# A change to a kernel

A Trainium2 kernel in Tile. Each change is traced through the code before it is run; then its result is given, and at the end why.

## The inputs

From the reference program:

~~~python
kernel_name = 'mk_adaln_d2_jaxref_r8_4f40ed'
~~~

The reference program's inputs, by name, type and shape:

~~~text
L0_attn_x: float32 [16, 512, 128]
L0_attn_w_attn: float32 [128, 384]
L0_attn_w_proj: float32 [128, 128]
L0_ffn_W_r: float32 [128, 128]
L0_ffn_W_k: float32 [128, 128]
L0_ffn_W_v: float32 [128, 128]
L0_ffn_mu_r: float32 [128]
L0_ffn_mu_k: float32 [128]
L0_c: float32 [16, 128]
L0_wmod: float32 [128, 768]
L1_attn_Wq: float32 [128, 128]
L1_attn_Wk: float32 [128, 128]
L1_attn_Wv: float32 [128, 128]
L1_attn_Wg: float32 [128, 128]
L1_attn_Wo: float32 [128, 128]
L1_attn_gn_w: float32 [128]
L1_attn_gn_b: float32 [128]
L1_ffn_Wqkv: float32 [384, 128]
L1_ffn_bqkv: float32 [384]
L1_ffn_Wo: float32 [128, 128]
L1_ffn_bo: float32 [128]
L1_ffn_g1: float32 [128]
L1_ffn_be1: float32 [128]
L1_ffn_g2: float32 [128]
L1_ffn_be2: float32 [128]
L1_ffn_Wg: float32 [8, 128]
L1_ffn_W1: float32 [8, 128, 512]
L1_ffn_b1: float32 [8, 512]
L1_ffn_W2: float32 [8, 512, 128]
L1_ffn_b2: float32 [8, 128]
L1_c: float32 [16, 128]
L1_wmod: float32 [128, 768]
~~~

## The kernel

This version passes the check below. Parts that the changes do not touch are left out, as marked.

~~~python
import math
from contextlib import ExitStack
from itertools import chain as chain_of, repeat
import numpy as np
import concourse.bass as bass
import concourse.tile as tile
from concourse import mybir
from concourse._compat import with_exitstack
from concourse.masks import make_identity
F32 = mybir.dt.float32
BF16 = mybir.dt.bfloat16
U32, I32 = mybir.dt.uint32, mybir.dt.int32
# ... lines 13 to 15 left out
P = 128
B, T, C = 16, 512, 128
NH, HD = 16, 8
MH, MD = 4, 32
NE, DF = 8, 512
NFC = DF // P
NBLK = 16
CH = 32
NCH = T // CH
NG = T // P
NC = P // CH
HV = HD + 1
RG, RH = 4, 4
GRP = 8
# ... lines 30 to 35 stand in the diff
ND = P // DUO
LN_EPS = 1e-5
DEN_EPS = 1e-6
NEG = -1e30
TS = 2 * P
REGION = B * T + TS
SPARE = NE * REGION
ROUTED = [2] * (NBLK // 2 - 1) + [1, 1]
PICKS = [0, 1] + [4] * (NBLK // 2 - 3) + [2, 0]
MOST, MOST_G = max(PICKS), 4 * max(ROUTED)
NPAIR = B * T // TS - sum(PICKS)
# ... lines 47 to 53 stand in the diff
NVEC = 12
NMOD = 7
NGATE = NMOD - 1
A_C0, A_WMOD0, A_ATTN, A_PROJ, A_R, A_K, A_V, A_END = np.cumsum(
    [0, B, 6 * C, 3 * C, C, C, C, C]
).tolist()
B_C1, B_WMOD1, B_Q, B_K, B_V, B_G, B_O, B_QKV, B_O2, B_GATE, B_END = np.cumsum(
    [0, B, 6 * C, C, C, C, C, C, 3 * C, C, NE]
# ... lines 62 to 72 stand in the diff
    f32 = np.float32
    c = np.zeros((P, K_END), f32)
    r = np.arange(P)
    c[:, K_BLK : K_BLK + P] = r[:, None] // HD == r[None, :] // HD
    c[:, K_OWN : K_OWN + RH * HV] = r[:, None] % RH == np.arange(RH * HV)[None, :] // HV
    c[:, K_HEAD : K_HEAD + RH] = r[:, None] % RH == np.arange(RH)[None, :]
    c[:, K_CAUSAL : K_CAUSAL + CH] = r[:, None] % CH <= np.arange(CH)[None, :]
    c[:, K_RANK : K_RANK + NE] = NE - np.arange(NE, dtype=f32)
    same = r[:, None] % DUO // B == r[None, :] % DUO // B
    c[:, K_MASK : K_MASK + P] = np.where(same, f32(0.0), f32(NEG))
    time = np.arange(T).reshape(NC, NG, CH).transpose(1, 0, 2).ravel()
    inv_freq = f32(1.0) / f32(10000.0) ** (np.arange(0, HD, 2, dtype=f32) / f32(HD))
    freqs = inv_freq[r % (RH * HD) // RH % (HD // 2)][:, None] * time.astype(f32)[None, :]
    head = r // (RH * HD) * RH + r % RH
    gamma = 1.0 - 2.0 ** (-5.0 - head.astype(np.float64))
    decay = gamma[:, None] ** (time.astype(np.float64) - T // 2)[None, :]
    for a, by in enumerate((decay * HD**-0.5, 1.0 / decay)):
        c[:, K_COS + a * T : K_COS + (a + 1) * T] = np.cos(freqs) * by
# ... lines 91 to 97 stand in the diff
    c[:, K_REG : K_REG + NE] = REGION * np.arange(NE)
# ... lines 99 to 104 stand in the diff
class Chain:
    def __init__(self, steps, ready, rank, of=None):
        self.steps, self.ready, self.rank, self.of = steps, ready, rank, of
        self.next, self.parts, self.ended = "", 0, False
    def start(self, until):
        at = self.ready
        for part in self.next.split("|"):
# ... lines 112 to 118 stand in the diff
    while True:
        while len(whole) < width and (steps := next(chains, None)) is not None:
            chain = Chain(steps, max(begin, free), rank(count))
            count += 1
            whole.append(chain)
            running.append(chain)
            begin = chain.ready + next(apart)
        if not running:
            return
        first = min(running, key=lambda chain: (chain.start(until), chain.rank))
        start, ends = first.start(until), [first.ready]
        for part in first.next.split("|"):
            if part:
# ... lines 132 to 137 stand in the diff
        took = next(first.steps, None)
        if took is None:
            running.remove(first)
            if first in whole:
                first.ended = True
                while whole and whole[0].ended:
                    free = max(free, whole.pop(0).ready)
            elif first.of is not None:
                first.of.parts -= 1
                first.of.ready = max(first.of.ready, first.ready)
                if first.of.parts == 0:
                    running.append(first.of)
        elif isinstance(took, Begun):
            running += [Chain(steps, first.ready, first.rank) for steps in took]
        elif isinstance(took, str):
            first.next = took
        else:
            first.parts = len(took)
            running.remove(first)
            running += [Chain(steps, first.ready, first.rank, first) for steps in took]
@with_exitstack
def tile_adaln(ctx: ExitStack, tc: tile.TileContext, x, wa, wb, vec, wex, const, out):
    nc = tc.nc
    mm = nc.tensor.matmul
    tt, ts = nc.vector.tensor_tensor, nc.vector.tensor_scalar
    stt = nc.vector.scalar_tensor_tensor
    cp = ctx.enter_context(tc.tile_pool(name="const", bufs=1))
    dp = ctx.enter_context(tc.tile_pool(name="dram", bufs=1, space=bass.MemoryType.DRAM))
    token_rows = dp.tile([B * T, R_LOG], F32, name="token_rows")
    sorted_rows = dp.tile([SPARE + TS, R_END], F32, name="sorted_rows")
    mod_rows = dp.tile([B, NMOD * C], F32, name="mod_rows")
    blocks = ExitStack()
    ap = blocks.enter_context(tc.tile_pool(name="causal", bufs=1))
    wa_sb = ap.tile([P, A_END], F32, name="wa_sb")
    trig = ap.tile([P, K_END - K_COS], F32, name="trig")
    vec_sb = cp.tile([P, NVEC], F32, name="vec_sb")
    con = cp.tile([P, K_COS], F32, name="con")
    wb_sb = cp.tile([P, B_END], F32, name="wb_sb")
    nc.scalar.dma_start(out=wa_sb, in_=wa)
    nc.scalar.dma_start(out=con, in_=const[:, 0:K_COS])
    nc.scalar.dma_start(out=trig, in_=const[:, K_COS:])
    nc.scalar.dma_start(out=vec_sb, in_=vec)
    nc.scalar.dma_start(out=wb_sb, in_=wb)
    wk = blocks.enter_context(tc.tile_pool(name="work", bufs=1))
    rp = blocks.enter_context(tc.tile_pool(name="rec", bufs=1))
    p1 = blocks.enter_context(tc.tile_pool(name="ps1", bufs=1, space=bass.MemoryType.PSUM))
    def bank_at(n):
        return p1.tile([P, T], F32, tag=f"bank{n}", name="bank")
# ... lines 186 to 189 left out
    def own(b, shape, tag, bufs=1):
        return wk.tile(shape, F32, tag=f"{tag}{b % WIDTH}", name=tag, bufs=bufs)
    def of_set(a, shape, tag):
        return wk.tile(shape, F32, tag=f"{tag}_{a}", name=tag, bufs=1)
    def work(tag, b, bufs=1):
        return own(b, [P, T], tag, bufs)
    free_values, free_sets = list(range(NVAL)), list(range(NATT))
    free_banks = list(range(NBANK))
    def taken(free):
        yield ""
        while not free:
            yield "D0.5"
        return free.pop(0)
    held = {}
    def banks(n):
        yield ""
        while len(free_banks) < n:
            yield "D0.5"
        got = []
        for _ in range(n):
            at = free_banks.pop(0)
            t = bank_at(at)
            held[id(t)] = (at, t)
            got.append(t)
# ... lines 214 to 217 left out
    def back(*tiles):
        for t in tiles:
            free_banks.append(held.pop(id(t))[0])
# ... lines 221 to 225 left out
    def wcol(sb, at, n=C):
        return sb[:, at : at + n]
# ... lines 228 to 233 left out
    blk = wcol(con, K_BLK)
    own_head = wcol(con, K_OWN, RH * HV)
    causal = wcol(con, K_CAUSAL, CH)
    mask = wcol(con, K_MASK)
# ... lines 238 to 246 left out
    tt(cen, ident, avg, ALU.subtract)
# ... lines 248 to 251 left out
    for n in range(NVAL):
        t = rp.tile([P, NCH, RH, RG * HV], F32, name=f"v_heads{n}")
        nc.gpsimd.memset(t, 0.0)
        v_heads.append(t)
        t = rp.tile([P, NG, 2, NH * HV], F32, name=f"v_chunks{n}")
        nc.vector.memset(t, 0.0)
        v_chunks.append(t)
        t = rp.tile([P, NG, NH, HV], F32, name=f"values{n}")
        nc.gpsimd.memset(t, 1.0)
        values.append(t)
        v_rows.append(dp.tile([CH, NCH, NH * HV], F32, name=f"v_rows{n}"))
    for n in range(NATT):
        t = rp.tile([P, RG, RH * HV, NCH], F32, name=f"states{n}")
        nc.gpsimd.memset(t, 0.0)
        states.append(t)
# ... lines 267 to 270 left out
    ts(wrot_v[:, :, 0:half], wqk[:, :, half:], -1.0, None, ALU.mult)
# ... lines 272 to 277 left out
    ts(cen_h, blk, -1.0 / HD, None, ALU.mult)
    tt(cen_h, cen_h, ident, ALU.add)
# ... lines 280 to 285 left out
    ts(omu, mu, -1.0, 1.0, ALU.mult, ALU.add)
    def modulation(sb, at_c, at_w, name):
        ct = sb[:, at_c : at_c + B]
        sg = cp.tile([P, B], F32, name=name + "_sg")
        nc.scalar.activation(sg, ct, AF.Sigmoid)
        tt(sg, sg, ct, ALU.mult)
        ps = next_bank()
        for i in range(6):
            mm(
                ps[:, i * B : (i + 1) * B],
# ... lines 296 to 300 left out
        m = cp.tile([P, 6, B], F32, name=name)
        nc.vector.tensor_copy(m.rearrange("p i b -> p (i b)"), ps[:, : 6 * B])
        for i in (1, 4):
            ts(m[:, i, :], m[:, i, :], 1.0, None, ALU.add)
        for i in (2, 5):
            g = m[:, i, :]
            sign = cp.tile([P, B], F32, name=f"{name}_s{i}")
            ts(sign, g, 0.0, 2.0, ALU.is_ge, ALU.mult)
            ts(sign, sign, -1.0, None, ALU.add)
            size = cp.tile([P, B], F32, name=f"{name}_a{i}")
            stt(size, g, -1.0, g, ALU.mult, ALU.max)
            stt(g, size, 0.25, sign, ALU.max, ALU.mult)
# ... lines 313 to 315 left out
    gbe2 = cp.tile([P, B], F32, name="gbe2")
    ts(gbe2, mod1[:, 5, :], v(V_BE2), None, ALU.mult)
    gg2 = cp.tile([P, B], F32, name="gg2")
    ts(gg2, mod1[:, 5, :], v(V_G2), None, ALU.mult)
    shift = cp.tile([P, B], F32, name="shift")
    ts(shift, mod1[:, 3, :], v(V_BO), None, ALU.add)
    of_entry = (mod0[:, 2], mod0[:, 5], mod1[:, 2], gbe2, mod1[:, 4], shift, gg2)
    for n0, tag in ((0, "q"), (4, "k")):
        ps = next_bank()
        some = of_entry[n0 : n0 + 4]
        for n, m in enumerate(some):
            nc.tensor.transpose(ps[0:B, n * C : (n + 1) * C], m, ident)
        width = len(some) * C
        mod_sb = work(tag, WIDTH - 1)[0:B, 0:width]
        nc.vector.tensor_copy(mod_sb, ps[0:B, 0:width])
        nc.sync.dma_start(out=mod_rows[:, n0 * C : n0 * C + width], in_=mod_sb)
    gain = cp.tile([P, C], F32, name="gain")
    for n in range(GRP):
        nc.sync.dma_start(out=gain[n * B : (n + 1) * B], in_=mod_rows[:, NGATE * C :])
    wend = ap.tile([P, 3, C], F32, name="wend")
    nc.vector.tensor_copy(wend[:, 0], wcol(wa_sb, A_PROJ))
    ts(wend[:, 1], wcol(wa_sb, A_V), 0.5, None, ALU.mult)
    ts(wend[:, 2], wcol(wb_sb, B_O), 0.5, None, ALU.mult)
    def apart(group, inst):
        tc.declare_no_dep(inst, group=group, reason="rows of different tokens")
        tc.add_to_no_dep_group(group, inst)
    def normed(b, xn):
# ... lines 343 to 354 left out
        for g in range(NG):
            ts(
# ... lines 357 to 360 left out
                ALU.subtract,
                ALU.mult,
            )
    def turned(xn, b, m, i, dst, parts):
        ps = yield from bank()
        yield "P0.9"
        for g in range(NG):
            nc.tensor.transpose(parts(ps)[:, g], xn[:, g, :], ident)
# ... lines 369 to 373 left out
    def norm(b, m, i, dst, parts):
        xn = groups(work("q", b))
        yield from normed(b, xn)
        yield from turned(xn, b, m, i, dst, parts)
    by_time = token_rows.rearrange("(g p s) k -> s p g k", s=B, p=P)
# ... lines 379 to 401 left out
    def spread_values(b, h, wv, a):
        vt, vh, vc, vr = values[a], v_heads[a], v_chunks[a], v_rows[a]
# ... lines 404 to 412 left out
        rows = vt.rearrange("p g n k -> p g (n k)")
# ... lines 414 to 416 left out
        for c in range(NC):
            at = slice(c * CH, (c + 1) * CH)
# ... lines 419 to 435 left out
    def attended(b, own_values, q, k):
# ... lines 437 to 440 left out
        def states_before():
# ... lines 442 to 450 left out
            for g in range(NG):
                yield "P0.35"
                for r in range(RG):
                    for n in range(2):
                        rows = slice(n * 64, (n + 1) * 64)
# ... lines 456 to 486 left out
        def copied(n, sums):
            yield "G1.5" if n else "A1.4"
            for r in range(n, RG, 2):
                rows = slice(r * 32, (r + 1) * 32)
                copy = nc.gpsimd.tensor_copy if n else nc.scalar.copy
                copy(state[rows, r], sums[rows])
        def within_chunks():
# ... lines 494 to 509 left out
            for rr in range(2):
                s_ps = yield from banks(2)
                yield "P1.4"
                for n in range(NG):
                    for c in range(NC):
                        for r in range(2):
                            rows = slice((2 * rr + r) * 32, (2 * rr + r + 1) * 32)
                            at = at_chunk(n * NC + c)
# ... lines 518 to 537 left out
            while not past:
                yield "D0.1"
            o_ps.extend((yield from banks(2)))
            for r in range(RG):
                while len(past) <= r // 2:
                    yield "D0.1"
# ... lines 544 to 571 left out
        free_values.append(own_values)
        free_sets.append(own_set)
        return o_ps, [o[:, 0 : 2 * NH * HV].rearrange("p (n k) -> p n k", k=HV) for o in o_ps]
    def closed(b, y, w, finish):
# ... lines 576 to 579 left out
        yt = work("h", b)
# ... lines 581 to 584 left out
        yield "V0.8"
        xb = X[b].rearrange("p g c -> p (g c)")
        tt(xb, xb, pr, ALU.add)
        back(pr)
    def linear_attention(b):
# ... lines 590 to 594 left out
        h = work("h", b)
        yield from norm(b, mod0, 0, h, spread)
        own_values = yield from taken(free_values)
        qk = [work(tag, b) for tag in "qk"]
# ... lines 599 to 604 left out
        def positive(a, ps):
            yield "A1.3"
# ... lines 607 to 609 left out
            yield "V0.7"
# ... lines 611 to 618 left out
        y = work("q", b)
        for a, o in enumerate(halves):
            yield "V1.0"
            rd = own(b, [P, 2 * NH], "rd", bufs=2)
            ts(rd, o[:, :, HD], DEN_EPS, None, ALU.add)
            nc.vector.reciprocal(rd, rd)
            tt(
                y[:, a * 2 * C : (a + 1) * 2 * C].rearrange("p (n d) -> p n d", d=HD),
                o[:, :, 0:HD],
                rd.unsqueeze(2).to_broadcast([P, 2 * NH, HD]),
# ... lines 629 to 637 left out
    def channel_mix(b, w):
        hs = work("h", b)
        yield from norm(b, mod0, 3, hs, groups)
        yield "G1.1"
        late = work("th", b)
        nc.scalar.mul(late[:, 0:1], hs[:, 0:1], -1.0)
        nc.gpsimd.tensor_tensor(late[:, 1:T], hs[:, 0 : T - 1], hs[:, 1:T], ALU.subtract)
        xk, xr = work("k", b), work("q", b)
        for n, t in ((1, xk), (0, xr)):
            yield "V0.7"
# ... lines 648 to 652 left out
        yield "A1.9"
        th = work("th", b)
        nc.scalar.activation(th, r_ps, AF.Tanh, scale=0.5)
        ka = work("h", b)
# ... lines 657 to 662 left out
        yield "V0.8"
# ... lines 664 to 668 left out
    def retention(b, w):
        h = work("h", b)
# ... lines 671 to 677 left out
        def queries_and_keys():
            for a in range(2):
# ... lines 680 to 684 left out
                while len(qk) < a:
                    yield "D0.1"
                yield "V1.4"
                t, rot = work("qk"[a], b), work("th", b)
                tt(t, ps, wcol(trig, a * T, T), ALU.mult)
                tt(rot, rot_ps, wcol(trig, K_SIN - K_COS + a * T, T), ALU.mult)
                back(ps, rot_ps)
                yield Begun([summed(a, t, rot)]) if a == 0 else [summed(a, t, rot)]
# ... lines 693 to 703 left out
        gate = work("th", b)
        nc.scalar.activation(gate, g_ps, AF.Tanh, scale=0.5)
        yield "V0.8"
# ... lines 707 to 709 left out
        y = work("q", b)
        def head_norm(a, o):
            yield "A0.4"
            yv = y[:, a * 2 * C : (a + 1) * 2 * C].rearrange("p (n d) -> p n d", d=HD)
            rd = own(b, [P, 2 * NH], "rd", bufs=2)
            nc.scalar.activation(yv, o[:, :, 0:HD], AF.Square)
            yield "V0.4"
# ... lines 717 to 719 left out
            yield "V0.6"
            nc.vector.reciprocal(rd, rd)
            tt(yv, o[:, :, 0:HD], rd.unsqueeze(2).to_broadcast([P, 2 * NH, HD]), ALU.mult)
            back(o_ps[a])
        yield [head_norm(a, o) for a, o in enumerate(halves)]
        def finish(yt, y_ps):
# ... lines 726 to 728 left out
            yield "V0.7"
            tt(yt, yt, gate, ALU.mult)
# ... lines 731 to 736 left out
    CE = C + NE
    w_end = cp.tile([P, 2, CE], F32, name="w_end")
    b_qkv = cp.tile([P, 3], F32, name="b_qkv")
    def router_weights():
        yield "V0.4"
        ts(wg, wcol(wb_sb, B_GATE, NE), v(V_G1), None, ALU.mult)
        nc.vector.tensor_copy(tri, wcol(con, K_TRI))
# ... lines 744 to 746 left out
        mm(
            wg_ps[:, NE : 2 * NE],
            lhsT=v(V_BE1).to_broadcast([P, P]),
# ... lines 750 to 753 left out
        yield "V0.2"
        nc.vector.tensor_copy(wgc.rearrange("p a e -> p (a e)"), wg_ps[:, 0 : 2 * NE])
        back(wg_ps)
        yield "V0.8"
# ... lines 758 to 763 left out
        yield "V0.3"
# ... lines 765 to 771 left out
                rhs=v(V_BO),
                start=True,
                stop=True,
            )
        yield "V0.5"
        nc.vector.tensor_copy(w_end[:, 0, C:CE], wo_ps[:, C:CE])
        tt(b_qkv, vec_sb[:, V_BQ : V_BQ + 3], bo_ps[:, 0:3], ALU.subtract)
        back(wo_ps, bo_ps)
    def both_layers(b):
        w = yield from linear_attention(b)
        yield from channel_mix(b, w)
        yield from retention(b, w)
        yield "G1.3"
        res, xn = work("k", b), groups(work("q", b))
        nc.gpsimd.tensor_tensor(
            groups(res), X[b], w[:, 3].unsqueeze(1).to_broadcast([P, NG, C]), ALU.add
        )
        nc.sync.dma_start(out=by_time[b, :, :, R_RES:R_X], in_=groups(res))
        yield from normed(b, xn)
        for n, op in ((4, ALU.mult), (5, ALU.add)):
            yield "G1.3"
            nc.gpsimd.tensor_tensor(xn, xn, w[:, n : n + 1].to_broadcast([P, NG, C]), op)
        nc.sync.dma_start(out=by_time[b, :, :, R_X:R_LOG], in_=xn)
        if b == 4:
            yield from router_weights()
    queued((both_layers(b) for b in range(B)), repeat(SPACE), WIDTH)
    blocks.close()
    wk = ctx.enter_context(tc.tile_pool(name="work2", bufs=2))
    tp = ctx.enter_context(tc.tile_pool(name="tiles", bufs=1))
    p1 = ctx.enter_context(tc.tile_pool(name="ps1b", bufs=1, space=bass.MemoryType.PSUM))
    free_banks[:] = range(8)
    free_k, free_att = [0, 1], [0, 1]
    free_tiles, free_w, free_in, free_hid = (list(range(n)) for n in (NTILE, NW, NIN, NHID))
    def work(tag, bufs=2):
        return wk.tile([P, T], F32, tag=tag, name=tag, bufs=bufs)
    def small(shape, tag, dtype=F32, bufs=2):
        return wk.tile(shape, dtype, tag=tag, name=tag, bufs=bufs)
    def table(shape, name, dtype=F32):
        return wk.tile(shape, dtype, name=name, bufs=1)
    by_group = token_rows.rearrange("(g p) k -> p g k", p=P)
    out_rows = out.rearrange("b t c -> (b t) c")
    count = table([P, NE], "count")
    nc.vector.tensor_copy(count, wcol(con, K_REG, NE))
    keeps = {}
    for n in sorted(set(ROUTED)):
# ... lines 817 to 829 stand in the diff
        nc.gpsimd.memset(t, 0.0)
        k_own.append(t)
        t = wk.tile([P, 4 * MH, ND, DUO], F32, name=f"att_own{n}", bufs=1)
        nc.vector.memset(t, 0.0)
        att_own.append(t)
    for n in range(NROW):
        t = wk.tile([P, 4, R_END], F32, name=f"rows{n}", bufs=1)
        rows_of.append(t)
    def duos(t):
# ... lines 839 to 854 stand in the diff
        for g in range(4):
            nc.tensor.transpose(groups(h_ps)[:, g, :], row[:, g, R_X:R_LOG], ident)
        yield "A0.6"
        h = work("hb", 3)
        nc.scalar.copy(h, h_ps)
# ... lines 860 to 864 left out
        q = work("q")
# ... lines 866 to 871 left out
        def keys(odd, step):
            yield step
            for n in range(odd, MH, 2):
                rows = slice(n * MD, (n + 1) * MD)
                src = duos(qk_ps[1])[rows]
                if odd:
                    ts(ko[rows, :, n], src, b_qkv[rows, 1:2], None, ALU.add)
                else:
                    nc.scalar.activation(
                        ko[rows, :, n], src, AF.Identity, bias=b_qkv[rows, 1:2]
                    )
        vt = wk.tile([P, 4, CE], F32, tag="vt", name="vt", bufs=3)
        def values():
# ... lines 885 to 891 left out
                    start=True,
                    stop=True,
                )
            yield "A0.8"
            for a, t in enumerate(halves(v_ps)):
# ... lines 897 to 903 stand in the diff
        yield [queries(), keys(0, "A1.3"), keys(1, "V1.5")]
        back(qk_ps[1])
        s_ps = yield from bank()
        yield "P1.4"
        for g in range(4):
# ... lines 909 to 917 left out
        free_k.append(ko_at)
        yield "V2.1"
        sc = work("sc")
        stt(
# ... lines 922 to 924 left out
            mask.unsqueeze(1).to_broadcast([P, 4, P]),
# ... lines 926 to 929 left out
        top = small([P, MH * 4], "top")
        nc.vector.tensor_reduce(top, duos(sc), AX.X, ALU.max)
        tt(duos(sc), duos(sc), top.unsqueeze(2).to_broadcast([P, MH * 4, DUO]), ALU.subtract)
# ... lines 933 to 935 left out
        tot = small([P, MH * 4], "tot")
        nc.vector.tensor_reduce(tot, duos(sc), AX.X, ALU.add)
        nc.vector.reciprocal(tot, tot)
        tt(duos(sc), duos(sc), tot.unsqueeze(2).to_broadcast([P, MH * 4, DUO]), ALU.mult)
        att = work("att")
# ... lines 941 to 944 left out
        for d in range(ND):
            rows = slice(d * DUO, (d + 1) * DUO)
            nc.scalar.copy(ao[rows, :, d], duos(att)[rows])
        while i not in valued:
            yield "D0.5"
        ot_ps = yield from bank()
        yield "P1.5"
        for g in range(4):
            for n in range(MH):
                mm(
                    ot_ps[n * MD : (n + 1) * MD, g * P : (g + 1) * P],
                    lhsT=vt[:, g, n * MD : (n + 1) * MD],
# ... lines 957 to 960 left out
        free_att.append(ao_at)
        yield "A0.7"
        o = work("o")
# ... lines 964 to 970 left out
                lhsT=groups(o)[:, g],
                rhs=w_end[:, 0],
                start=True,
                stop=True,
            )
# ... lines 976 to 985 stand in the diff
        mv = small([P, 4, 2], "r_mv")
        for g in range(4):
            nc.vector.bn_stats(st[:, g, :], row[:, g, R_X:R_LOG])
        for g in range(4):
            nc.vector.bn_aggr(mv[:, g, :], st[:, g, :])
        yield "G1.3"
        rs = small([P, 4], "r_rs")
        nc.gpsimd.tensor_tensor(rs, mv[:, :, 1], eps4, ALU.add)
        nc.gpsimd.tensor_tensor(rs, rs, power, ALU.pow)
        yield "V0.6"
        off = small([P, 4], "r_off")
# ... lines 997 to 1007 stand in the diff
                row[:, g, R_X:R_LOG],
                row[:, g, R_X:R_LOG],
                AF.Identity,
                bias=off[:, g : g + 1],
                scale=rs[:, g : g + 1],
            )
    def route(k, first, n, eq):
        yield "V0.8"
        ng = 4 * n
        hot = small([P, MOST_G, NE], "hot", BF16)[:, 0:ng]
        top = small([P, MOST_G], "top4")[:, 0:ng]
        nc.vector.tensor_tensor(
            eq, eq, wgc[:, 1, :].unsqueeze(1).to_broadcast([P, ng, NE]), ALU.add
        )
        nc.vector.tensor_reduce(top, eq, AX.X, ALU.max)
        nc.vector.tensor_tensor(
            eq, eq, top.unsqueeze(2).to_broadcast([P, ng, NE]), ALU.is_equal
        )
        yield "V0.8"
        nc.vector.tensor_tensor(
            eq, eq, wcol(con, K_RANK, NE).unsqueeze(1).to_broadcast([P, ng, NE]), ALU.mult
        )
        best = small([P, MOST_G], "first")[:, 0:ng]
        nc.vector.tensor_reduce(best, eq, AX.X, ALU.max)
        nc.vector.tensor_tensor(
            hot, eq, best.unsqueeze(2).to_broadcast([P, ng, NE]), ALU.is_equal
        )
        while len(counted) < first:
            yield "D0.5"
# ... lines 1037 to 1039 left out
        mm(pos_ps[:, 0 : ng * NE], lhsT=tri, rhs=hot_f, start=True, stop=True)
        mm(pos_ps[:, ng * NE : 2 * ng * NE], lhsT=ones, rhs=hot_f, start=True, stop=True)
        yield "V0.95"
        cnt = small([P, NE, ng + 1], f"cnt{n}")
        nc.vector.tensor_copy(cnt[:, :, 0], count)
        nc.vector.tensor_copy(
            cnt[:, :, 1:], pos_ps[:, ng * NE : 2 * ng * NE].rearrange("p (g e) -> p e g", e=NE)
        )
        cum = wk.tile([P, NE, ng + 1], F32, tag=f"cum{n}", name="cum", bufs=4)
        nc.vector.tensor_tensor_scan(
            cum.rearrange("p e g -> p (e g)"),
            keeps[n].rearrange("p e g -> p (e g)"),
            cnt.rearrange("p e g -> p (e g)"),
            0.0,
            ALU.mult,
            ALU.add,
# ... lines 1056 to 1064 stand in the diff
            pos,
            pos_ps[:, 0 : ng * NE].rearrange("p (g e) -> p g e", e=NE),
            cum[:, :, 0:ng].rearrange("p e g -> p g e"),
            ALU.add,
        )
        back(pos_ps)
        nc.vector.tensor_tensor(pos, pos, hot, ALU.mult)
        to = small([P, MOST_G], "to")[:, 0:ng]
        nc.vector.tensor_reduce(to, pos, AX.X, ALU.add)
        idx = small([P, MOST_G], "idx", U32, bufs=4)[:, 0:ng]
        nc.vector.tensor_copy(idx, to)
        for g in range(ng):
            yield "G1.3"
            i = first + g // 4
            put = nc.gpsimd.indirect_dma_start(
                out=sorted_rows,
                out_offset=bass.IndirectOffsetOnAxis(ap=idx[:, g : g + 1], axis=0),
                in_=rows_of[i % NROW][:, g % 4],
# ... lines 1083 to 1088 stand in the diff
            yield "D0.5"
        chosen.append(k)
        if PICKS[k]:
            yield "V2.0"
# ... lines 1093 to 1129 stand in the diff
            ALU.add,
        )
# ... lines 1132 to 1187 stand in the diff
        yield from taken(free_tiles)
        yield from taken(free_w)
        yield "S1.2"
        row = nc.sync.value_load(picked[0:1, 0, at : at + 1], min_val=0, max_val=SPARE)
        e = nc.sync.value_load(picked[0:1, 1, at : at + 1], min_val=0, max_val=NE - 1)
# ... lines 1193 to 1199 stand in the diff
            in_=sorted_rows[bass.ds(row, n)].rearrange("(p a) k -> p a k", a=parts),
# ... lines 1201 to 1206 stand in the diff
            nc.tensor.transpose(x_ps[:, a * P : (a + 1) * P], x_in[:, a, R_X:R_LOG], ident)
        yield part_of("A0.55")
        y = tp.tile([P, TS], F32, tag="y", name="y", bufs=NTILE)[:, 0:n]
        nc.scalar.activation(y, x_ps[:, 0:n], AF.Identity, bias=v(V_BE1), scale=v(V_G1))
        back(x_ps)
        hid = []
        yield from taken(free_hid)
        h_ps = yield from banks(2)
        def half_hidden(d):
            yield part_of("P1.05")
# ... lines 1217 to 1224 left out
            yield part_of("A0.95")
            for f in range(2 * d, 2 * d + 2):
                part = slice(f % 2 * n, (f % 2 + 1) * n)
# ... lines 1228 to 1231 left out
        hid += [tp.tile([P, 2 * TS], F32, tag=f"hid{d}", name="hid", bufs=NHID) for d in range(2)]
        yield [half_hidden(d) for d in range(2)]
        o_ps = yield from bank()
        yield part_of("P2.0")
# ... lines 1236 to 1243 left out
        free_hid.append(0)
        yield part_of("V0.5")
        stt(y, o_ps[:, 0:n], w[:, E_B2:E_END], y, ALU.add, ALU.add)
        free_w.append(0)
        back(o_ps)
        a_ps = yield from bank()
        yield part_of("P0.35")
        for a in range(parts):
            nc.tensor.transpose(a_ps[:, a * P : (a + 1) * P], y[:, a * P : (a + 1) * P], ident)
        yield part_of("V0.75")
        st = tp.tile([P, 2, 6], F32, tag="l_st", name="l_st", bufs=NTILE)
        mv = tp.tile([P, 2, 2], F32, tag="l_mv", name="l_mv", bufs=NTILE)
        for a in range(parts):
            nc.vector.bn_stats(st[:, a, :], a_ps[:, a * C : (a + 1) * C])
        for a in range(parts):
            nc.vector.bn_aggr(mv[:, a, :], st[:, a, :])
        yield "G0.95"
        rs = tp.tile([P, 2], F32, tag="l_rs", name="l_rs", bufs=NTILE)[:, 0:parts]
        nc.gpsimd.tensor_tensor(rs, mv[:, 0:parts, 1], eps4[:, 0:parts], ALU.add)
# ... lines 1263 to 1269 stand in the diff
        z = tp.tile([P, 2, C], F32, tag="z", name="z", bufs=NTILE)[:, 0:parts]
        for a in range(parts):
            nc.scalar.activation(
                z[:, a],
                a_ps[:, a * P : (a + 1) * P],
                AF.Identity,
                bias=off[:, a : a + 1],
                scale=rs[:, a : a + 1],
# ... lines 1278 to 1284 stand in the diff
            yield "G1.3"
            sent = nc.gpsimd.indirect_dma_start(
                out=out_rows,
                out_offset=bass.IndirectOffsetOnAxis(ap=to[:, a : a + 1], axis=0),
                in_=z[:, a],
                in_offset=None,
                bounds_check=B * T - 1,
                oob_is_err=False,
# ... lines 1293 to 1312 stand in the diff
        k, n, first = of_block[i]
        row = yield from attention(i)
        if k not in logits:
            logits[k] = wk.tile([P, MOST_G, NE], F32, tag="logits", name="logits", bufs=4)[:, 0 : 4 * n]
            ready[k] = 0
        at = 4 * (i - first)
        yield from normed_rows(i, row, logits[k][:, at : at + 4])
# ... lines 1320 to 1326 stand in the diff
    a = {name: np.asarray(value) for name, value in inputs.items()}
    def packed(*columns):
        return np.ascontiguousarray(np.concatenate(columns, axis=1))
    natural = np.arange(C).reshape(RG, RH, HD)
    by_i = natural.transpose(0, 2, 1).ravel()
    by_head = natural.transpose(1, 0, 2).ravel()
    wa = packed(
        a["L0_c"].T,
# ... lines 1335 to 1339 left out
        a["L0_ffn_W_r"].T,
        a["L0_ffn_W_k"].T,
        a["L0_ffn_W_v"].T,
    )
    wb = packed(
        a["L1_c"].T,
        a["L1_wmod"],
        a["L1_attn_Wq"].T[:, by_i],
        a["L1_attn_Wk"].T[:, by_i],
        a["L1_attn_Wv"].T[:, by_head],
        a["L1_attn_Wg"].T,
        a["L1_attn_Wo"].T,
        a["L1_ffn_Wqkv"].T,
        a["L1_ffn_Wo"].T,
        a["L1_ffn_Wg"].T,
    )
    vec = packed(
        *(
            a[name].reshape(-1, C).T
# ... lines 1359 to 1372 left out
    experts = np.ascontiguousarray(
        np.concatenate(
# ... lines 1375 to 1380 left out
            axis=2,
        )
    )
    arrays = {
        "x": np.ascontiguousarray(a["L0_attn_x"]),
# ... lines 1386 to 1392 left out
    args = [
        nc.dram_tensor(
# ... lines 1395 to 1398 left out
    args.append(nc.dram_tensor("out_x", (B, T, C), F32, kind="ExternalOutput").ap())
# ... lines 1400 to 1405 left out
~~~

## The check

Each version is built for the chip and then run in the instruction-level simulator with its race detector on. The run must end, and the outputs must be finite and agree with the reference within bounds. A version can fail by a data race, a semaphore race, a deadlock, NaN or inf, wrong values, a read of memory that it has not written, or a refusal by the build. The simulator fills memory that was never written with NaN and refuses most reads of bytes that still belong to an earlier tile. Tile gives a tile its slot at its first write; tiles of one tag take their slots in the order in which the code first writes them, while other ready work may be reordered; a deadlock over slots is found when the kernel is built.

## Change 1, to the kernel above

~~~diff
--- before.py
+++ after.py
@@ -30,6 +30,7 @@
 DUO = 2 * B
 WIDTH = 5
 SPACE = 10.0
+LANDING = 4.5
 NTILE, NW, NIN, NHID = 7, 5, 6, 3
 NBANK = 8
 NVAL, NATT = 3, 2
@@ -47,7 +48,7 @@
 NROW = 7
 NSLOT = NPAIR + NE - 1
 NPART = NPAIR * 2
-R_RES, R_X, R_LOG, R_G, R_ID, R_END = np.cumsum([0, C, C, NE, C, 1]).tolist()
+R_RES, R_X, R_LOG, R_ID, R_G, R_END = np.cumsum([0, C, C, NE, 1, C]).tolist()
 E_W1, E_W2, E_B1, E_B2, E_END = np.cumsum([0, DF, DF, NFC, 1]).tolist()
 NONE = 1 << 20
 V_MUR, V_MUK, V_GNW, V_GNB, V_BQ, V_BK, V_BV, V_BO, V_G1, V_BE1, V_G2, V_BE2 = range(12)
@@ -62,11 +63,11 @@
 ).tolist()
 (
     K_BLK, K_OWN, K_HEAD, K_CAUSAL, K_RANK, K_MASK, K_TRI, K_TOK, K_SLOT, K_FILL, K_REG, K_NEXT, K_TIE,
-    K_EXP, K_COS, K_SIN, K_END,
+    K_EXP, K_ROW, K_COS, K_SIN, K_END,
 ) = np.cumsum(
     [
         0, P, RH * HV, RH, CH, NE, P, P, 4 * NBLK, NSLOT, NPART, NE, MOST * NE, MOST * NE, MOST * NE,
-        2 * T, 2 * T,
+        3, 2 * T, 2 * T,
     ]
 ).tolist()
 def constants():
@@ -91,7 +92,7 @@
         c[:, K_SIN + a * T : K_SIN + (a + 1) * T] = np.sin(freqs) * by
     c[:, K_TRI : K_TRI + P] = r[:, None] < r[None, :]
     group = np.arange(4 * NBLK)
-    c[:, K_TOK : K_TOK + 4 * NBLK] = (r % B * T + r // B)[:, None] + GRP * group[None, :]
+    c[:, K_TOK : K_TOK + 4 * NBLK] = NONE - (r % B * T + r // B)[:, None] - GRP * group[None, :]
     c[:, K_SLOT : K_SLOT + NSLOT] = np.arange(NSLOT)
     c[:, K_FILL : K_FILL + NPART] = P * np.arange(NPART)
     place = np.arange(MOST * NE)
@@ -99,6 +100,7 @@
     c[:, K_NEXT : K_NEXT + MOST * NE] = REGION * (place % NE) + TS * (place // NE)
     c[:, K_TIE : K_TIE + MOST * NE] = place / (MOST * NE)
     c[:, K_EXP : K_EXP + MOST * NE] = place % NE
+    c[:, K_ROW : K_ROW + 3] = np.stack([2 * r, 2 * r + 1, r], axis=1)
     return c
 class Begun(list):
     pass
@@ -112,7 +114,7 @@
             if part:
                 at = max(at, until.get(part[0], 0.0))
         return at
-def queued(chains, apart, width, rank=lambda n: n):
+def queued(chains, apart, width, rank=lambda n: n, now=[0.0]):
     chains, whole, running, begin, free = iter(chains), [], [], 0.0, 0.0
     until = dict.fromkeys("PVAGS", 0.0)
     count = 0
@@ -132,6 +134,7 @@
                 ends.append(start + float(part[1:]))
                 if part[0] in until:
                     until[part[0]] = ends[-1]
+        now[0] = start
         if first.next:
             first.ready = max(ends) + 0.1
         first.next = ""
@@ -817,13 +820,8 @@
         t = keeps[n] = table([P, NE, 4 * n + 1], f"keep{n}")
         nc.gpsimd.memset(t, 1.0)
         nc.gpsimd.memset(t[:, :, 0:1], 0.0)
-    blank = table([P, 2, R_END], "blank")
-    nc.gpsimd.memset(blank, 0.0)
-    nc.vector.memset(blank[:, :, R_ID:R_END].bitcast(U32), NONE)
-    blank_rows = lambda at: sorted_rows[at].rearrange("(p a) k -> p a k", a=2)
-    nc.sync.dma_start(out=blank_rows(slice(SPARE, SPARE + TS)), in_=blank)
-    next_row = table([1, MOST, NE], "next_row")
-    nc.vector.tensor_copy(next_row.rearrange("p a e -> p (a e)"), con[0:1, K_NEXT : K_NEXT + MOST * NE])
+    next_row = table([P, MOST, NE], "next_row")
+    nc.vector.tensor_copy(next_row.rearrange("p a e -> p (a e)"), con[:, K_NEXT : K_NEXT + MOST * NE])
     k_own, att_own, rows_of = [], [], []
     for n in range(2):
         t = wk.tile([P, 4 * ND, MH, DUO], F32, name=f"k_own{n}", bufs=1)
@@ -839,16 +837,19 @@
         return t.rearrange("p (n m) -> p n m", m=DUO)
     def halves(ps):
         return [t[:, 0 : 2 * CE].rearrange("p (g k) -> p g k", k=CE) for t in ps]
-    valued = []
+    valued, now = [], [0.0]
+    def wait_until(us):
+        return "D%.1f" % max(0.0, us - now[0])
     def attention(i):
         yield ""
         while len(scattered) <= i - NROW:
             yield "D0.5"
+        yield wait_until(landed.get(i - NROW, 0.0))
         yield "S0.4"
         row = rows_of[i % NROW]
         nc.sync.dma_start(out=row[:, :, R_RES:R_LOG], in_=by_group[:, 4 * i : 4 * i + 4])
         if i < NROW:
-            nc.gpsimd.tensor_copy(row[:, :, R_G:R_ID], gain.unsqueeze(1).to_broadcast([P, 4, C]))
+            nc.gpsimd.tensor_copy(row[:, :, R_G:R_END], gain.unsqueeze(1).to_broadcast([P, 4, C]))
         yield "D4.0"
         h_ps = yield from bank()
         yield "P0.7"
@@ -897,7 +898,7 @@
                 nc.scalar.copy(vt[:, 2 * a : 2 * a + 2], t)
             back(*v_ps)
             yield "G0.3"
-            nc.gpsimd.tensor_copy(row[:, :, R_LOG:R_G], vt[:, :, C:])
+            nc.gpsimd.tensor_copy(row[:, :, R_LOG:R_ID], vt[:, :, C:])
             yield ""
             valued.append(i)
         yield Begun([values()])
@@ -976,10 +977,10 @@
         yield "V0.9"
         for a, t in enumerate(halves(pr_ps)):
             both = slice(2 * a, 2 * a + 2)
-            tt(row[:, both, R_X:R_G], t, row[:, both, R_X:R_G], ALU.add)
+            tt(row[:, both, R_X:R_ID], t, row[:, both, R_X:R_ID], ALU.add)
         back(*pr_ps)
         return row
-    counted, scattered, chosen, filled, ready = [], [], [], [], {}
+    counted, scattered, chosen, landed, ready = [], [], [], {-1: 0.0}, {}
     def normed_rows(i, row, eq):
         yield "V1.75"
         st = small([P, 4, 6], "r_st")
@@ -997,11 +998,11 @@
         stt(off, mv[:, :, 0], -1.0, rs, ALU.mult, ALU.mult)
         nc.vector.tensor_tensor(
             eq,
-            row[:, :, R_LOG:R_G],
+            row[:, :, R_LOG:R_ID],
             rs.unsqueeze(2).to_broadcast([P, 4, NE]),
             ALU.mult,
         )
-        nc.vector.tensor_copy(row[:, :, R_ID].bitcast(U32), con[:, K_TOK + 4 * i : K_TOK + 4 * i + 4])
+        nc.vector.tensor_copy(row[:, :, R_ID], con[:, K_TOK + 4 * i : K_TOK + 4 * i + 4])
         yield "A1.95"
         for g in range(4):
             nc.scalar.activation(
@@ -1056,9 +1057,6 @@
         )
         nc.vector.tensor_copy(count, cum[:, :, ng])
         counted.extend(range(first, first + n))
-        yield ""
-        if first + n == NBLK:
-            yield Begun([blanks(cum[:, :, ng])])
         yield "V0.9"
         pos = small([P, MOST_G, NE], "pos")[:, 0:ng]
         nc.vector.tensor_tensor(
@@ -1083,6 +1081,7 @@
                 in_offset=None,
             )
             apart("rows", put.ins)
+            landed[i] = landed[-1] = now[0] + LANDING
             if g % 4 == 3:
                 scattered.append(i)
         while len(chosen) < k or len(scattered) < first + n:
@@ -1093,37 +1092,35 @@
             picked = whole_tiles(cum[:, :, ng], PICKS[k])
             yield Begun(expert_tile(picked, at, 2) for at in range(PICKS[k]))
         if first + n == NBLK:
-            while not filled:
-                yield "D0.5"
             yield from last_tiles(cum[:, :, ng])
     def whole_tiles(upto, npick):
-        key = small([1, MOST, NE], "key")
-        tt(key, upto[0:1].unsqueeze(1).to_broadcast([1, MOST, NE]), next_row, ALU.subtract)
+        key = small([P, MOST, NE], "key")
+        tt(key, upto.unsqueeze(1).to_broadcast([P, MOST, NE]), next_row, ALU.subtract)
         key_f = key.rearrange("p a e -> p (a e)")
-        tt(key_f, key_f, con[0:1, K_TIE : K_TIE + MOST * NE], ALU.subtract)
-        best = small([1, 8], "best")
+        tt(key_f, key_f, con[:, K_TIE : K_TIE + MOST * NE], ALU.subtract)
+        best = small([P, 8], "best")
         nc.vector.max(out=best, in_=key_f)
-        pick = small([1, MOST, MOST * NE], "pick")[:, 0:npick]
+        pick = small([P, MOST, MOST * NE], "pick")[:, 0:npick]
         tt(
             pick,
-            key_f.unsqueeze(1).to_broadcast([1, npick, MOST * NE]),
-            best[:, 0:npick].unsqueeze(2).to_broadcast([1, npick, MOST * NE]),
+            key_f.unsqueeze(1).to_broadcast([P, npick, MOST * NE]),
+            best[:, 0:npick].unsqueeze(2).to_broadcast([P, npick, MOST * NE]),
             ALU.is_equal,
         )
-        both = small([1, 2, MOST, MOST * NE], "both")[:, :, 0:npick]
+        both = small([P, 2, MOST, MOST * NE], "both")[:, :, 0:npick]
         for n, by in enumerate(
-            (next_row.rearrange("p a e -> p (a e)"), con[0:1, K_EXP : K_EXP + MOST * NE])
+            (next_row.rearrange("p a e -> p (a e)"), con[:, K_EXP : K_EXP + MOST * NE])
         ):
-            tt(both[:, n], pick, by.unsqueeze(1).to_broadcast([1, npick, MOST * NE]), ALU.mult)
-        sums = small([1, 2, MOST], "sums")[:, :, 0:npick]
+            tt(both[:, n], pick, by.unsqueeze(1).to_broadcast([P, npick, MOST * NE]), ALU.mult)
+        sums = small([P, 2, MOST], "sums")[:, :, 0:npick]
         nc.vector.tensor_reduce(sums, both, AX.X, ALU.add)
-        picked = small([1, 2, MOST], "picked", I32, bufs=4)[:, :, 0:npick]
+        picked = small([P, 2, MOST], "picked", I32, bufs=4)[:, :, 0:npick]
         nc.vector.tensor_copy(picked, sums)
-        used = small([1, NE], "used")
+        used = small([P, NE], "used")
         nc.vector.tensor_reduce(used, pick.rearrange("p j (a e) -> p e j a", e=NE), AX.XY, ALU.add)
         stt(
             next_row,
-            used.unsqueeze(1).to_broadcast([1, MOST, NE]),
+            used.unsqueeze(1).to_broadcast([P, MOST, NE]),
             float(TS),
             next_row,
             ALU.mult,
@@ -1132,56 +1129,74 @@
         return picked
     def slots(upto):
         at = next_row[:, 0]
-        left = table([1, NE], "left")
-        tt(left, upto[0:1], at, ALU.subtract)
-        fill = table([1, NE, NPART], "fill")
+        left = table([P, NE], "left")
+        tt(left, upto, at, ALU.subtract)
+        fill = table([P, NE, NPART], "fill")
         tt(
             fill,
-            left.unsqueeze(2).to_broadcast([1, NE, NPART]),
-            con[0:1, K_FILL : K_FILL + NPART].unsqueeze(1).to_broadcast([1, NE, NPART]),
+            left.unsqueeze(2).to_broadcast([P, NE, NPART]),
+            con[:, K_FILL : K_FILL + NPART].unsqueeze(1).to_broadcast([P, NE, NPART]),
             ALU.is_gt,
         )
-        pairs = table([1, 2, NE], "pairs")
+        pairs = table([P, 2, NE], "pairs")
         nc.vector.tensor_reduce(pairs, fill.rearrange("p e (j a) -> p a e j", a=2), AX.X, ALU.add)
-        halves_of = table([1, 2, NE], "halves_of")
+        halves_of = table([P, 2, NE], "halves_of")
         ts(halves_of[:, 0], pairs[:, 1], 2.0, None, ALU.mult)
         tt(halves_of[:, 1], pairs[:, 0], pairs[:, 1], ALU.subtract)
-        upto_part = table([1, 2 * NE], "upto_part")
-        one16 = table([1, 2 * NE], "one16")
+        upto_part = table([P, 2 * NE], "upto_part")
+        one16 = table([P, 2 * NE], "one16")
         nc.vector.memset(one16, 1.0)
         flat = halves_of.rearrange("p a e -> p (a e)")
         nc.vector.tensor_tensor_scan(upto_part, one16, flat, 0.0, ALU.mult, ALU.add)
-        start = table([1, 2 * NE], "start")
+        start = table([P, 2 * NE], "start")
         tt(start, upto_part, flat, ALU.subtract)
-        base = table([1, 2, NE], "base")
+        base = table([P, 2, NE], "base")
         for a in range(2):
             stt(base[:, a], start[:, a * NE : (a + 1) * NE], -float(P), at, ALU.mult, ALU.add)
         stt(base[:, 1], halves_of[:, 0], float(P), base[:, 1], ALU.mult, ALU.add)
-        slot_n = con[0:1, K_SLOT : K_SLOT + NSLOT]
-        unit = table([1, NSLOT], "unit")
-        most = table([1, 1], "most")
+        slot_n = con[:, K_SLOT : K_SLOT + NSLOT]
+        unit = table([P, NSLOT], "unit")
+        most = table([P, 1], "most")
         ts(most, upto_part[:, NE - 1 : NE], 0.5, float(NPAIR), ALU.mult, ALU.min)
         stt(unit, slot_n, most, slot_n, ALU.min, ALU.add)
         def all_slots(t):
-            return t.unsqueeze(1).to_broadcast([1, NSLOT, 2 * NE])
-        units = unit.unsqueeze(2).to_broadcast([1, NSLOT, 2 * NE])
-        ind, tmp = table([1, NSLOT, 2 * NE], "ind"), table([1, 2, NSLOT, 2 * NE], "tmp")
+            return t.unsqueeze(1).to_broadcast([P, NSLOT, 2 * NE])
+        units = unit.unsqueeze(2).to_broadcast([P, NSLOT, 2 * NE])
+        ind, tmp = table([P, NSLOT, 2 * NE], "ind"), table([P, 3, NSLOT, 2 * NE], "tmp")
         tt(ind, all_slots(start), units, ALU.is_le)
         tt(tmp[:, 0], all_slots(upto_part), units, ALU.is_gt)
         tt(ind, ind, tmp[:, 0], ALU.mult)
         stt(tmp[:, 0], units, float(P), all_slots(base.rearrange("p a e -> p (a e)")), ALU.mult, ALU.add)
+        for a in range(2):
+            tt(
+                tmp[:, 2, :, a * NE : (a + 1) * NE],
+                upto.unsqueeze(1).to_broadcast([P, NSLOT, NE]),
+                tmp[:, 0, :, a * NE : (a + 1) * NE],
+                ALU.subtract,
+            )
+        tt(tmp[:, 2], tmp[:, 2], ind, ALU.mult)
         ts(tmp[:, 0], tmp[:, 0], -float(SPARE), None, ALU.add)
         tt(tmp[:, 0], tmp[:, 0], ind, ALU.mult)
-        tt(tmp[:, 1], all_slots(con[0:1, K_EXP : K_EXP + 2 * NE]), ind, ALU.mult)
-        sums = table([1, 2, NSLOT], "slot_sums")
+        tt(tmp[:, 1], all_slots(con[:, K_EXP : K_EXP + 2 * NE]), ind, ALU.mult)
+        sums = table([P, 3, NSLOT], "slot_sums")
         nc.vector.tensor_reduce(
             sums.rearrange("p n s -> p (n s)"), tmp.rearrange("p n s k -> p (n s) k"), AX.X, ALU.add
         )
         ts(sums[:, 0], sums[:, 0], float(SPARE), None, ALU.add)
-        picked = table([1, 2, NSLOT], "slot_picked", I32)
-        nc.vector.tensor_copy(picked, sums)
-        return picked
-    def expert_tile(picked, at, parts):
+        picked = table([P, 2, NSLOT], "slot_picked", I32)
+        nc.vector.tensor_copy(picked, sums[:, 0:2])
+        real, within = table([P, NSLOT, 2], "real", I32), table([P, NSLOT, 2], "within")
+        for a, b, at, n in ((0, NPAIR, 0, 2), (NPAIR, NSLOT, 2, 1)):
+            tt(
+                within[:, a:b, 0:n],
+                con[:, K_ROW + at : K_ROW + at + n].unsqueeze(1).to_broadcast([P, b - a, n]),
+                sums[:, 2, a:b].unsqueeze(2).to_broadcast([P, b - a, n]),
+                ALU.is_lt,
+            )
+        nc.vector.memset(within[:, NPAIR:, 1], 0.0)
+        ts(real, within, -1.0, None, ALU.mult)
+        return picked, real
+    def expert_tile(picked, at, parts, real=None):
         n = parts * P
         def part_of(step):
             return step if parts == 2 else "|".join(t[0] + str(0.6 * float(t[1:])) for t in step.split("|"))
@@ -1193,7 +1208,8 @@
         w = tp.tile([P, E_END], F32, tag="w", name="w", bufs=NW)
         nc.sync.dma_start(out=w, in_=wex[bass.ds(e, 1)].rearrange("a p k -> p (a k)"))
         yield from taken(free_in)
-        yield "S0.8"
+        yield wait_until(landed[-1])
+        yield "S%.1f" % (0.8 + max(0.0, landed[-1] - now[0]))
         x_in = tp.tile([P, 2, R_END], F32, tag="x_in", name="x_in", bufs=NIN)
         got = nc.sync.dma_start(
             out=x_in[:, 0:parts],
@@ -1201,6 +1217,15 @@
         )
         tc.add_to_no_dep_group("rows", got.ins)
         yield "D4.0"
+        if real is not None:
+            yield part_of("V0.4")
+            words = x_in[:, 0:parts, R_X:R_G].bitcast(I32)
+            tt(
+                words,
+                words,
+                real[:, at, 0:parts].unsqueeze(2).to_broadcast([P, parts, R_G - R_X]),
+                ALU.bitwise_and,
+            )
         x_ps = yield from bank()
         yield part_of("P0.35")
         for a in range(parts):
@@ -1263,7 +1288,7 @@
         nc.gpsimd.tensor_tensor(rs, rs, power[:, 0:parts], ALU.pow)
         yield "V0.3"
         to = tp.tile([P, 2], U32, tag="l_to", name="l_to", bufs=NTILE)[:, 0:parts]
-        nc.vector.tensor_copy(to, x_in[:, 0:parts, R_ID].bitcast(U32))
+        ts(to, x_in[:, 0:parts, R_ID], -1.0, float(NONE), ALU.mult, ALU.add)
         off = tp.tile([P, 2], F32, tag="l_off", name="l_off", bufs=NTILE)[:, 0:parts]
         stt(off, mv[:, 0:parts, 0], -1.0, rs, ALU.mult, ALU.mult)
         yield part_of("A0.95")
@@ -1278,7 +1303,7 @@
             )
         back(a_ps)
         yield part_of("V0.85")
-        tt(z, z, x_in[:, 0:parts, R_G:R_ID], ALU.mult)
+        tt(z, z, x_in[:, 0:parts, R_G:R_END], ALU.mult)
         tt(z, z, x_in[:, 0:parts, R_RES:R_X], ALU.add)
         free_in.append(0)
         for a in range(parts):
@@ -1293,20 +1318,10 @@
             )
             apart("out", sent.ins)
         free_tiles.append(0)
-    def blanks(upto):
-        yield "V0.2"
-        ends = table([1, NE], "ends", I32)
-        nc.vector.tensor_copy(ends, upto[0:1])
-        for e in range(NE):
-            yield "A1.0"
-            end = nc.scalar.value_load(ends[0:1, e : e + 1], min_val=0, max_val=SPARE - TS)
-            put = nc.scalar.dma_start(out=blank_rows(bass.ds(end, TS)), in_=blank)
-            apart("rows", put.ins)
-        filled.append(0)
     def last_tiles(upto):
-        yield "V5.0"
-        picked = slots(upto)
-        yield Begun(expert_tile(picked, s, 2 if s < NPAIR else 1) for s in range(NSLOT))
+        yield "V6.5"
+        picked, real = slots(upto)
+        yield Begun(expert_tile(picked, s, 2 if s < NPAIR else 1, real) for s in range(NSLOT))
     of_block = [(k, n, sum(ROUTED[:k])) for k, n in enumerate(ROUTED) for _ in range(n)]
     logits = {}
     def attend_and_route(i):
@@ -1320,7 +1335,7 @@
         ready[k] += 1
         if ready[k] == n:
             yield Begun([route(k, first, n, logits[k])])
-    queued((attend_and_route(i) for i in range(NBLK)), chain_of([8.0] * 6, repeat(11.0)), NROW)
+    queued((attend_and_route(i) for i in range(NBLK)), chain_of([8.0] * 6, repeat(11.0)), NROW, now=now)
 def kernel(**inputs):
     import concourse.bacc as bacc
     from concourse.bass_utils import run_bass_kernel_spmd
~~~

### Trace

1. The hunks, in order.
- `LANDING`: a scheduling number.
- Row layout: `R_ID` = 264, `R_G` = 265, `R_END` = 393 (before: gain 264:392, id 392).
- `K_ROW`: 3 new columns of `con`, holding 2r, 2r+1, r.
- `K_TOK` now holds `NONE - token`.
- `queued`, `wait_until`, `landed`: emission order only.
- `blank`, `blank_rows`, the DMA to `sorted_rows[SPARE:SPARE+TS]`: removed. `next_row` goes to 128 partitions.
- `attention`, `normed_rows`: slices renamed, id copied as float.
- `route`: `blanks` and the `filled` wait removed.
- `whole_tiles`, `slots`: shapes `[1,…]` to `[P,…]`; new `tmp[:, 2]`, `within`, `real`.
- `expert_tile`: `bitwise_and` on `x_in[:, 0:parts, R_X:R_G]`, `to` by arithmetic, gain slice `R_G:R_END`.
- `last_tiles`: passes `real`.

2. Layout. `R_LOG:R_ID` = 256:264 is 8 logits. `R_X:R_ID` = 128:264 is 136 = `CE`, matching `halves`. Gain is written to 265:393 once per buffer (`if i < NROW`) and the per-block DMA covers only 0:256, so it survives. The slices agree.

3. Token id. `NONE - token` is at most 2^20, exact in fp32. `to = -id + NONE` returns the token; a masked id of 0.0 gives `NONE`, which `bounds_check=B * T - 1, oob_is_err=False` drops. Closed by that bound.

4. Space and constants. `K_ROW` lies before `K_COS`, so `con` (`const[:, 0:K_COS]`) holds it. Going from 1 to 128 partitions leaves bytes per partition unchanged. `PICKS` = [0,1,4,4,4,4,4,2,0], sum 23, `NPAIR` = 32 − 23 = 9, `NSLOT` = 16. `tmp` grows by 16·16·4 = 1024 B, `real` and `within` add 128 B each, `con` 12 B; `blank` frees 2·393·4 = 3144 B. Net use falls.

5. Is `upto` valid on all partitions? `cum` comes from `count` (copied from `K_REG`, equal in every row) and from the matmul with `lhsT=ones`. The definition of `ones` is left out; the position sum already reads `cum` on 128 partitions. `K_NEXT`, `K_TIE`, `K_EXP`, `K_SLOT`, `K_FILL` are written as `c[:, …]`, all rows alike.

6. The mask arithmetic. `tmp[:, 2]` = `upto` − start row, formed before `SPARE` is subtracted from `tmp[:, 0]`, then multiplied by `ind`. `sums[:, 2, s]` is the count of real rows from the slot's start, 0 for an unused slot. Pair slots load `(p a)` with a=2, row 2p+a, compared with 2r and 2r+1. Single slots (9..15) use `K_ROW + 2`, row p. `within[:, NPAIR:, 1]` is set to 0.0, so all of `within` is written. `real` = −1 or 0 as int32, all ones or no bits. The mask itself is right.

7. Legality of the `bitwise_and`. Both inputs are SBUF, int32, start partition 0; the start column 128 is 4-byte aligned. The Trainium skill, "DVE: scalar operands, raw-bit mode, write accounting and state across instructions", states that AND in bit-vector mode is exact on the 32-bit lane. No printed operand breaks a stated rule.

8. Removed waits. `blanks` took with it `apart("rows", put.ins)` and `while not filled`. `last_tiles` still follows `len(scattered) < first + n`, so every scatter is emitted before the last loads. The load `got` is only added to the group, not declared free of dependences, so Tile orders it behind earlier scatters. `wait_until(landed[-1])`: key −1 is preset. `landed.get(i - NROW, 0.0)` at i=6 reads key −1, a delay only. `now[0]` is set before `next(first.steps)`. No race appears here.

9. Who writes `sorted_rows` now? Only the scatter in `route`, at rows `REGION·e` up to `upto[e]` − 1. Rows past each expert's end and rows `SPARE:SPARE+TS` have no writer: the two writers were `blanks` and the removed `nc.sync.dma_start(out=blank_rows(slice(SPARE, SPARE + TS)), in_=blank)`.

10. Who reads them? `in_=sorted_rows[bass.ds(row, n)]` loads 256 or 128 whole rows. After 23 picked tiles, 8192 − 5888 = 2304 rows remain over 8 experts. An expert with 300 left has 3 halves: one pair and one single, where the single holds 44 real rows and 84 unwritten ones. An expert with 200 left takes a pair slot with 56 unwritten rows. An unused slot has `ind` = 0, so `sums[:, 0]` = `SPARE` and every loaded row is unwritten. Only when all eight remainders are multiples of 128 is there no tail, and then 18 halves fill at most 9 pair plus a few single slots out of 16, leaving slots on `SPARE`. Unwritten rows are loaded on every input.

11. What does that load bring? The DRAM tile `sorted_rows` has pool `dp`, `bufs=1`, its own name, and no earlier tile on its bytes. Never-written memory is NaN in the simulator, so those rows of `x_in` become NaN in all 393 columns. The load is itself a read of memory the kernel has not written, which the check lists as a failure; whether the simulator stops at a DMA source read or lets the NaN fill through is not shown by the printed lines.

12. Does the mask clear every NaN? It covers `R_X:R_G` = 128:265: x, logits, id. Transposes, matmuls and statistics therefore see finite values. Left unmasked: `R_RES:R_X` (0:128) and `R_G:R_END` (265:393). `tt(z, z, x_in[:, 0:parts, R_G:R_END], ALU.mult)` multiplies finite `z` by NaN, and `tt(z, z, x_in[:, 0:parts, R_RES:R_X], ALU.add)` adds NaN. `z` holds NaN on those partitions, and the indirect DMA reads `z[:, a]` as source. Those partitions have `to` = `NONE` and are skipped, so `out_rows` stays finite.

13. `whole_tiles` loads pass `real=None`. A pick with fewer than 256 rows present would load unwritten rows unmasked; the earlier version had no blanks at that time either, and the choice is by largest `key`. At k=1, 2048 rows over 8 experts give some expert at least 256. The arithmetic is only widened, so this is unchanged and data-dependent.

14. Weighing. No build refusal, race or deadlock follows from the printed lines. Certain on every schedule: the last tiles load never-written rows of `sorted_rows`, first at the load `got`; then NaN sits in `x_in` and is read as float by the gain multiply. Outputs should be right, since the mask and the bound drop those rows. The load of unwritten DRAM comes first, but by the stated fill rule it yields NaN rather than a refusal, and that NaN is then carried in `x_in` and `z`. The forecast is a failure by NaN on the way, with a flagged read of unwritten memory second and a pass possible if only outputs are tested.

Verdict before the run: it produces NaN or inf (chance of passing: 30 in 100).

### Result

The version produced NaN or inf.

~~~text
NonfiniteError: sorted_rows_61 has 19650 nan elements, 19.53125%
~~~

## Why change 1 failed

Another version passed the same check. Against the failing version (the hunks that bear on the fault; 8 others are left out):

~~~diff
--- before.py
+++ after.py
@@ -780,6 +780,16 @@
         nc.vector.tensor_copy(w_end[:, 0, C:CE], wo_ps[:, C:CE])
         tt(b_qkv, vec_sb[:, V_BQ : V_BQ + 3], bo_ps[:, 0:3], ALU.subtract)
         back(wo_ps, bo_ps)
+    def blank_rows(b):
+        yield "G0.7"
+        blank = work("h", b)[:, 0:R_END]
+        nc.gpsimd.memset(blank, 0.0)
+        nc.gpsimd.memset(blank[:, R_ID:R_END], float(NONE))
+        for e in range(NE + 1):
+            nc.sync.dma_start(
+                out=sorted_rows[e * REGION : e * REGION + TS].rearrange("(p a) k -> p a k", a=2),
+                in_=blank.unsqueeze(1).to_broadcast([P, 2, R_END]),
+            )
     def both_layers(b):
         w = yield from linear_attention(b)
         yield from channel_mix(b, w)
@@ -797,6 +807,7 @@
         nc.sync.dma_start(out=by_time[b, :, :, R_X:R_LOG], in_=xn)
         if b == 4:
             yield from router_weights()
+            yield from blank_rows(b)
     queued((both_layers(b) for b in range(B)), repeat(SPACE), WIDTH)
     blocks.close()
     wk = ctx.enter_context(tc.tile_pool(name="work2", bufs=2))
@@ -1162,19 +1173,18 @@
         def all_slots(t):
             return t.unsqueeze(1).to_broadcast([P, NSLOT, 2 * NE])
         units = unit.unsqueeze(2).to_broadcast([P, NSLOT, 2 * NE])
+        last = table([P, 2 * NE], "last")
         ind, tmp = table([P, NSLOT, 2 * NE], "ind"), table([P, 3, NSLOT, 2 * NE], "tmp")
         tt(ind, all_slots(start), units, ALU.is_le)
         tt(tmp[:, 0], all_slots(upto_part), units, ALU.is_gt)
         tt(ind, ind, tmp[:, 0], ALU.mult)
         stt(tmp[:, 0], units, float(P), all_slots(base.rearrange("p a e -> p (a e)")), ALU.mult, ALU.add)
-        for a in range(2):
-            tt(
-                tmp[:, 2, :, a * NE : (a + 1) * NE],
-                upto.unsqueeze(1).to_broadcast([P, NSLOT, NE]),
-                tmp[:, 0, :, a * NE : (a + 1) * NE],
-                ALU.subtract,
-            )
-        tt(tmp[:, 2], tmp[:, 2], ind, ALU.mult)
+        tt(tmp[:, 2], tmp[:, 0], ind, ALU.mult)
+        for a, b, size in ((0, NPAIR, TS), (NPAIR, NSLOT, P)):
+            ts(last[:, 0:NE], upto, -float(size), None, ALU.add)
+            tt(last[:, 0:NE], last[:, 0:NE], con[:, K_REG : K_REG + NE], ALU.max)
+            nc.vector.tensor_copy(last[:, NE:], last[:, 0:NE])
+            tt(tmp[:, 0, a:b], tmp[:, 0, a:b], last.unsqueeze(1).to_broadcast([P, b - a, 2 * NE]), ALU.min)
         ts(tmp[:, 0], tmp[:, 0], -float(SPARE), None, ALU.add)
         tt(tmp[:, 0], tmp[:, 0], ind, ALU.mult)
         tt(tmp[:, 1], all_slots(con[:, K_EXP : K_EXP + 2 * NE]), ind, ALU.mult)
@@ -1185,18 +1195,18 @@
         ts(sums[:, 0], sums[:, 0], float(SPARE), None, ALU.add)
         picked = table([P, 2, NSLOT], "slot_picked", I32)
         nc.vector.tensor_copy(picked, sums[:, 0:2])
-        real, within = table([P, NSLOT, 2], "real", I32), table([P, NSLOT, 2], "within")
-        for a, b, at, n in ((0, NPAIR, 0, 2), (NPAIR, NSLOT, 2, 1)):
+        tt(sums[:, 2], sums[:, 2], sums[:, 0], ALU.subtract)
+        taken_rows = table([P, NSLOT, 2], "taken_rows")
+        for a, b, n, at in ((0, NPAIR, 2, K_ROW), (NPAIR, NSLOT, 1, K_ROW + 2)):
             tt(
-                within[:, a:b, 0:n],
-                con[:, K_ROW + at : K_ROW + at + n].unsqueeze(1).to_broadcast([P, b - a, n]),
+                taken_rows[:, a:b, 0:n],
+                con[:, at : at + n].unsqueeze(1).to_broadcast([P, b - a, n]),
                 sums[:, 2, a:b].unsqueeze(2).to_broadcast([P, b - a, n]),
                 ALU.is_lt,
             )
-        nc.vector.memset(within[:, NPAIR:, 1], 0.0)
-        ts(real, within, -1.0, None, ALU.mult)
-        return picked, real
-    def expert_tile(picked, at, parts, real=None):
+            ts(taken_rows[:, a:b, 0:n], taken_rows[:, a:b, 0:n], float(NONE), None, ALU.mult)
+        return picked, taken_rows
+    def expert_tile(picked, at, parts, taken_rows=None):
         n = parts * P
         def part_of(step):
             return step if parts == 2 else "|".join(t[0] + str(0.6 * float(t[1:])) for t in step.split("|"))
@@ -1217,15 +1227,6 @@
         )
         tc.add_to_no_dep_group("rows", got.ins)
         yield "D4.0"
-        if real is not None:
-            yield part_of("V0.4")
-            words = x_in[:, 0:parts, R_X:R_G].bitcast(I32)
-            tt(
-                words,
-                words,
-                real[:, at, 0:parts].unsqueeze(2).to_broadcast([P, parts, R_G - R_X]),
-                ALU.bitwise_and,
-            )
         x_ps = yield from bank()
         yield part_of("P0.35")
         for a in range(parts):
@@ -1288,7 +1289,10 @@
         nc.gpsimd.tensor_tensor(rs, rs, power[:, 0:parts], ALU.pow)
         yield "V0.3"
         to = tp.tile([P, 2], U32, tag="l_to", name="l_to", bufs=NTILE)[:, 0:parts]
-        ts(to, x_in[:, 0:parts, R_ID], -1.0, float(NONE), ALU.mult, ALU.add)
+        if taken_rows is None:
+            nc.vector.tensor_copy(to, x_in[:, 0:parts, R_ID])
+        else:
+            nc.vector.tensor_tensor(to, x_in[:, 0:parts, R_ID], taken_rows[:, at, 0:parts], ALU.max)
         off = tp.tile([P, 2], F32, tag="l_off", name="l_off", bufs=NTILE)[:, 0:parts]
         stt(off, mv[:, 0:parts, 0], -1.0, rs, ALU.mult, ALU.mult)
         yield part_of("A0.95")
~~~

The message names the source of the load `in_=sorted_rows[bass.ds(row, n)]`. 19650 elements are 50 rows of `R_END` = 393 words; 50 of 256 is 19.53125%, so a pair slot (`TS` = 256) likely loaded 206 real rows and 50 rows past an expert's end.

After the change only the scatter in `route` writes `sorted_rows`. In the passing kernel the same load was protected by `blanks`, which wrote `TS` rows at each expert's end, and by the DMA to `slice(SPARE, SPARE + TS)`; both were removed. The deciding rule comes from the check and the message: unwritten memory is NaN, and a float source holding NaN is refused at the load. The `bitwise_and` runs afterwards.

The repair cures it. `ALU.min` with `last` pulls a slot's start back to `upto` minus its size, clamped by `ALU.max` to the region start. `blank_rows` writes `TS` rows at `e * REGION` for e up to `NE`, which includes `SPARE`. `taken_rows` raises the repeated rows' targets to `NONE`.

By the code, likely only the checker objects: masked rows get `to` = `NONE`, which `bounds_check=B * T - 1` drops, and tokens do not mix in `expert_tile`'s printed lines (not run).

The trace in hindsight. Steps 9 and 10 decided it: no writer past each expert's end or at `SPARE`, and whole rows loaded. Two claims are false. Step 14 says that the load "yields NaN rather than a refusal"; the run was refused at the load. Step 13 calls the picks data-dependent; by `ROUTED` and `PICKS`, at least 2048 unpicked rows over 8 experts remain before every pick, so the expert with the largest `key` always has 256 rows and no pick loads an unwritten row.

The result settles the doubt of step 11: the simulator stops at the load and reports it as NaN in `sorted_rows`. Step 14 placed the failure later, "carried in `x_in` and `z`"; the run never reached that. That second fault, the unmasked gain and residual of step 12, is absent from the passing version, which loads only written rows.

Step 5 rested on the left-out `ones`; step 8 guessed how Tile treats `got` in the group. The passing version keeps both, in the simulator only.

To carry over. When a change removes padding writes to a DRAM scratch tile, list the writer of every row that each fixed-size load at a run-time offset can reach, tails and spare region included. A mask applied after the load comes too late, because the check refuses NaN in the load's source.
